# A change to a kernel

A Trainium2 kernel in raw Bass. Each change is traced through the code before it is run; then its result is given, and at the end why.

## The inputs

From the reference program:

~~~python
kernel_name = 'mk_xattn_ffn_d1_seqx_r4_77ce2e'
~~~

The reference program's inputs, by name, type and shape:

~~~text
x: float32 [16, 128, 512]
ctx_1024: float32 [16, 128, 256]
L0_xattn_Wq: float32 [512, 512]
L0_xattn_bq: float32 [512]
L0_xattn_Wk: float32 [256, 512]
L0_xattn_bk: float32 [512]
L0_xattn_Wv: float32 [256, 512]
L0_xattn_bv: float32 [512]
L0_xattn_Wkv_dca: float32 [256, 1024]
L0_xattn_bkv_dca: float32 [1024]
L0_xattn_qn_w: float32 [32]
L0_xattn_qn_b: float32 [32]
L0_xattn_kn_w: float32 [32]
L0_xattn_kn_b: float32 [32]
L0_xattn_kn_dca_w: float32 [32]
L0_xattn_kn_dca_b: float32 [32]
L0_xattn_Wo: float32 [512, 512]
L0_xattn_bo: float32 [512]
L0_ffn_kernel: float32 [512, 512]
L0_ffn_bias: float32 [512]
~~~

## The kernel

This version passes the check below. Parts that the changes do not touch are left out, as marked.

~~~python
from contextlib import ExitStack
import numpy as np
import concourse.bass as bass
from concourse import mybir
FP32 = mybir.dt.float32
FP32R = mybir.dt.float32r
FP16 = mybir.dt.float16
BF16 = mybir.dt.bfloat16
I32 = mybir.dt.int32
ALU = mybir.AluOpType
ACT = mybir.ActivationFunctionType
AX = mybir.AxisListType
class Batch:
    def __init__(self, const, reg=None):
        self.const, self.reg = const, reg
        self.parity = const % 2
    def back(self, n):
        return Batch(self.const - n, self.reg)
    def has(self, n):
        return self.reg is not None or self.const >= n
    def first(self):
        return self.reg is None and self.const == 0
    def second(self):
        return self.reg is None and self.const == 1
    def index(self):
        return self.const if self.reg is None else self.reg * 2 + self.const
    def scaled(self, n, k):
        if self.reg is None:
            return n * self.const + k
        return self.reg * (2 * n) + (n * self.const + k)
class Signal:
    def __init__(self, sem, per_batch=1, step=1):
        self.sem, self.n, self.step = sem, per_batch, step
    def of(self, batch, k=None):
        k = self.n if k is None else k
        return self.sem, batch.scaled(self.n * self.step, k * self.step)
class ParitySignal:
    def __init__(self, sems, step=16):
        self.sems, self.step = sems, step
    def sem(self, batch):
        return self.sems[batch.parity]
    def of(self, batch):
        return self.sems[batch.parity], self.step * (batch.const // 2 + 1)
def xattn_ffn(nc, x, ctx, Wq, bq, Wk, bk, Wv, bv, Wkv_dca, bkv_dca, qn_w, qn_b, kn_w, kn_b,
              kn_dca_w, kn_dca_b, Wo, bo, ffn_kernel, ffn_bias, out, dca_scratch, stack_scratch):
    B, T, D = x.shape
    CD = ctx.shape[2]
    DCA = 16
    MAIN = ctx.shape[1] - DCA
    H = 16
    HD = D // H
    P = 128
    XC, YC = D // P, CD // P
    G = 4
    HG = H // G
    VW = 2 * HD + 2
# ... lines 57 to 62 left out
    with ExitStack() as stack:
        def sb(name, shape, dt=FP32):
            return stack.enter_context(nc.sbuf_tensor(name, shape, dt))
        def signal(name, per_batch=1, step=1):
            return Signal(stack.enter_context(nc.semaphore(name)), per_batch, step)
        def parity_signal(name, step=16):
            return ParitySignal([stack.enter_context(nc.semaphore(f"{name}{p}")) for p in range(2)], step)
        bank = [stack.enter_context(nc.psum_tensor(f"bank{i}", [P, 512], FP32)) for i in range(8)]
        ident = sb("ident", [P, P])
# ... lines 72 to 81 left out
        head_mean = sb("head_mean", [P, 4, XC, H])
# ... lines 83 to 89 stand in the diff
        norm_w = sb("norm_w", [P, 6, HD])
# ... lines 91 to 103 left out
        fk_cols, fk_inv = sb("fk_cols", [P, 2, XC]), sb("fk_inv", [P, D])
        fk_int = sb("fk_int", [P, XC, D], BF16)
        fk_scale = sb("fk_scale", [P, D])
# ... lines 107 to 117 left out
        xT_hi, xT_lo = sb("xT_hi", [P, XC, P], FP32R), sb("xT_lo", [P, XC, P], FP32R)
# ... lines 119 to 122 left out
        q_sq, k_sq, q_n, k_n = (spent[1][:, i] for i in range(4))
# ... lines 124 to 134 left out
        k_raw = sb("k_raw", [P, 2, D])
        v_aug = sb("v_aug", [P, 2, H, VW])
        qk_ss, qk_small = sb("qk_ss", [P, 2, H]), sb("qk_small", [P, 6, 2, H])
        q_hi, q_lo = sb("q_hi", [P, XC, P], FP16), sb("q_lo", [P, XC, P], FP16)
        k_hi, k_lo = sb("k_hi", [P, XC, P], FP16), sb("k_lo", [P, XC, P], FP16)
        q_stack = sb("q_stack", [P, 2, HG, XC, P], FP16)
# ... lines 141 to 146 left out
        fk_abs, fk_mag = prob_store[:, 0], seg_out[:].rearrange("p a h s d -> p (a h s d)")
# ... lines 148 to 151 left out
        minus_half = sb("minus_half", [P, 1])
# ... lines 153 to 155 left out
        pool_steps, dve_steps = signal("pool_steps"), signal("dve_steps")
        bias_parted = signal("bias_parted")
        idents_made, tiles_made, sel_made = signal("idents_made"), signal("tiles_made"), signal("sel_made")
# ... lines 159 to 161 left out
        wd_centred, wkv_centred, wq_centred = signal("wd_centred"), signal("wkv_centred"), signal("wq_centred")
        kvdca_ready, kvdca_copied = signal("kvdca_ready"), signal("kvdca_copied")
        wkhi_ready, wqhi_ready, wvhi_ready, wohi_ready = (
            signal(n) for n in ("wkhi_ready", "wqhi_ready", "wvhi_ready", "wohi_ready"))
        wklo_ready, wqlo_ready, wvlo_ready, wolo_ready = (
            signal(n) for n in ("wklo_ready", "wqlo_ready", "wvlo_ready", "wolo_ready"))
# ... lines 168 to 171 left out
        dcat_ready, dcaT_ready, dcan_ready = signal("dcat_ready"), signal("dcaT_ready"), signal("dcan_ready")
        dcahi_ready, dcalo_ready = signal("dcahi_ready"), signal("dcalo_ready")
        bv_sum_ready = signal("bv_sum_ready")
        outb_ready, out_bias_ready = signal("outb_ready"), signal("out_bias_ready")
        fkabs_ready, fkT_ready = signal("fkabs_ready"), signal("fkT_ready")
        fcols_ready, fwide_ready = signal("fcols_ready"), signal("fwide_ready")
        fkscale_ready, fkint_ready, fbias_ready = signal("fkscale_ready"), signal("fkint_ready"), signal("fbias_ready")
# ... lines 179 to 182 left out
        kstack_in, qstack_in = parity_signal("kstack_in", 32), parity_signal("qstack_in", 64)
# ... lines 184 to 188 left out
        xhi_ready, xlo_ready = signal("xhi_ready"), signal("xlo_ready")
        k_ready, q_ready, v_ready = signal("k_ready"), signal("q_ready"), signal("v_ready")
        kraw_ready, qraw_ready, vaug_ready = signal("kraw_ready"), signal("qraw_ready"), signal("vaug_ready")
        ksq_ready, qsq_ready = signal("ksq_ready"), signal("qsq_ready")
        kss_ready, qss_ready = signal("kss_ready"), signal("qss_ready")
# ... lines 194 to 197 left out
        qn_ready, kn_ready = signal("qn_ready"), signal("kn_ready")
        qhi_ready, khi_ready = signal("qhi_ready"), signal("khi_ready")
        qlo_ready, klo_ready = signal("qlo_ready"), signal("klo_ready")
        dcacols_ready = signal("dcacols_ready", 2)
        qhi_put, qlo_put, k_put = signal("qhi_put", 1, 16), signal("qlo_put", 1, 16), signal("k_put", 2, 16)
        scores_ready = signal("scores_ready", G)
# ... lines 204 to 232 left out
        def run(engine, step, setup=None):
            setup = setup or {}
            for t in range(-3, B + 2):
                if t in setup:
                    setup[t]()
                step(*stages(t))
        @block.sync
        def _(sp):
# ... lines 241 to 257 left out
            for n, b in enumerate((bk, bv)):
# ... lines 259 to 265 stand in the diff
                     bias_parts[:, part])
# ... lines 267 to 273 left out
            def flat(t):
                return t.rearrange("p c n -> p (c n)")
# ... lines 276 to 278 left out
            def step(L, A, N, Bt, C, D):
# ... lines 280 to 285 left out
                if N is not None:
                    put = stack_scratch[N.parity]
                    pair = put.rearrange("w s (d g) n -> w (s d) (g n)", g=HG)
                    k_to, q_to = rows(k_stack[:, N.parity]), rows(q_stack[:, N.parity])
# ... lines 290 to 296 left out
                    sp.wait_ge(*dcacols_ready.of(N))
                    sp.dma_start(put[0, 1], flat(k_lo[:])).then_inc(k_put.sem, 16)
                    sp.wait_ge(*qhi_ready.of(N))
                    sp.dma_start(put[1, 0], flat(q_hi[:])).then_inc(qhi_put.sem, 16)
                    sp.wait_ge(*qlo_ready.of(N))
                    sp.dma_start(put[1, 1], flat(q_lo[:])).then_inc(qlo_put.sem, 16)
                    if N.has(2):
                        sp.wait_ge(*shifted_ready.of(N.back(2)))
# ... lines 305 to 311 stand in the diff
                                         ).then_inc(qstack_in.sem(N), 16)
                    if N.first():
                        sp.wait_ge(kvdca_ready.sem, 4)
                    if N.has(2):
                        sp.wait_ge(*xplus_ready.of(N.back(2)))
                    sp.dma_start(x_res[N.parity], x[N.index()]).then_inc(xres_loaded.sem(N), 16)
                    if N.first():
                        sp.wait_ge(kvdca_copied.sem, 4)
                        sp.dma_start(dca_scratch.rearrange("(j p) n -> p j n", p=P), kv_dca[:, :, 1]).then_inc(dca_stored.sem, 16)
                        sp.wait_ge(dca_stored.sem, 16)
                    if N.has(2):
                        sp.wait_ge(*pv_ready.of(N.back(2)))
                    sp.dma_start(v_aug[MAIN:P, N.parity, :, HD:2 * HD],
                                 dca_rows[N.index()].rearrange("p (h d) -> p h d", d=HD)
# ... lines 326 to 332 stand in the diff
        @block.gpsimd
        def _(pool):
            g = nc.gpsimd
            idents = (ident, ident16, identb)
            for t in idents:
                g.memset(t[:], 0.0).then_inc(pool_steps.sem, 1)
            pool.wait_ge(pool_steps.sem, 3)
            for t in idents:
                g.affine_select(out=t[:], in_=t[:], compare_op=ALU.not_equal, fill=1.0, base=0,
                                pattern=[[-1, P]], channel_multiplier=1).then_inc(idents_made.sem, 1)
# ... lines 343 to 362 stand in the diff
            def setup_rows():
                pool.wait_ge(norms_in.sem, 16 * 6)
                g.tensor_copy(norm_rows[:], norm_w[0:1].unsqueeze(3).to_broadcast([1, 6, HD, HG])
# ... lines 366 to 371 stand in the diff
            def step(L, A, N, Bt, C, D):
                def centred():
                    if C is not None:
# ... lines 375 to 378 left out
                        g.tensor_tensor(f_small[:, 6:7], f_small[:, 1:2], minus_half[:], ALU.pow
# ... lines 380 to 442 left out
                if Bt is not None:
# ... lines 444 to 448 left out
                    g.tensor_tensor(x_plus, x_res[Bt.parity], out_bias[:], ALU.add).then_inc(xplus_ready.sem, 1)
# ... lines 450 to 452 left out
                    combine(1)
# ... lines 454 to 460 stand in the diff
                    if L.has(2):
# ... lines 462 to 464 left out
                                    ).then_inc(xn_ready.sem, 1)
# ... lines 466 to 472 stand in the diff
            def copy(dst, src):
                return s.activation(dst, src, ACT.Copy)
            def load(into, dst, src):
                act.dma_start(dst, src).then_inc(into.sem, 16)
# ... lines 477 to 501 left out
            def setup_selectors():
                act.wait_ge(rows_selected.sem, 1)
                for seg, lo, hi in ((0, 0, MAIN), (1, MAIN, P)):
                    copy(sel[:, :, lo:hi], sel_rows[:].rearrange("p (h s) -> p h s", s=2)[:, :, seg:seg + 1]
                         .to_broadcast([P, H, hi - lo])).then_inc(sel_made.sem, 1)
# ... lines 507 to 510 left out
            def setup_columns_left():
                act.wait_ge(fkpair_ready.sem, 1)
                for c, into in ((2, prob_store[:, 1]), (3, fk_mag)):
                    s.activation(into, fk_raw[:, c], ACT.Abs).then_inc(fkmag_ready.sem, 1)
            def setup_squares():
                for j in range(2):
                    act.wait_ge(kvdca_ready.sem, j + 1)
                    copy(kv_dca[:, j, 0], bank[4 + j][:, :]).then_inc(kvdca_copied.sem, 1)
                act.wait_ge(kvdca_copied.sem, 2)
                s.activation(dca_sq[:], kv_dca[:, :, 0], ACT.Square).then_inc(dcasq_ready.sem, 1)
            def setup_values():
                for j in range(2):
                    act.wait_ge(kvdca_ready.sem, j + 3)
                    copy(kv_dca[:, j, 1], bank[7 - j][:, :]).then_inc(kvdca_copied.sem, 1)
            def setup_heads():
                act.wait_ge(dcass_ready.sem, 1)
                s.activation(dca_small[:, 1], dca_small[:, 0], ACT.Ln).then_inc(dcaln_ready.sem, 1)
                act.wait_ge(dcaln_ready.sem, 1)
                s.activation(dca_small[:, 2], dca_small[:, 1], ACT.Exp, scale=-0.5).then_inc(dcaexp_ready.sem, 1)
# ... lines 530 to 535 stand in the diff
                src = bank[4 + j][:, :]
                s.activation(kdca_hi[:, :, P * j:P * (j + 1)], src.rearrange("p (c n) -> p c n", n=P), ACT.Identity,
                             bias=affine[:, 5:6], scale=affine[:, 4:5]).then_inc(dcahi_ready.sem, 1)
                s.activation(dca_n[:, j], src, ACT.Identity, bias=affine[:, 5:6], scale=affine[:, 4:5]
# ... lines 540 to 553 stand in the diff
                    return t.rearrange("p c n -> p (c n)")
# ... lines 555 to 574 left out
                def high(hi, n, n_ready, keys, put, done):
                    act.wait_ge(*n_ready.of(N))
                    if N.has(1):
                        act.wait_ge(*put.of(N.back(1)))
                    copy(hi[:, :, 0:keys], n.rearrange("p (c n) -> p c n", n=P)[:, :, 0:keys]).then_inc(done.sem, 1)
                if N is not None:
# ... lines 581 to 587 stand in the diff
                    copy(v_aug[0:MAIN, N.parity, :, 0:HD],
                         bank[3][0:MAIN, :].rearrange("p (h d) -> p h d", d=HD)).then_inc(vaug_ready.sem, 1)
                if A is not None:
# ... lines 591 to 593 left out
                    copy(flat(yT_hi[:]), bank[1][:, 0:CD]).then_inc(yhi_ready.sem, 1)
                    act.wait_ge(*xT_ready.of(A))
                    if A.has(1):
                        act.wait_ge(*q_ready.of(A.back(1)))
                    copy(flat(xT_hi[:]), bank[0][:, :]).then_inc(xhi_ready.sem, 1)
                    if A.first():
# ... lines 600 to 617 stand in the diff
                        act.wait_ge(*kt_ready.of(A.back(2)))
# ... lines 619 to 626 stand in the diff
                if A is not None:
                    act.wait_ge(*q_ready.of(A))
# ... lines 629 to 642 stand in the diff
                    act.wait_ge(*frnd_ready.of(C))
                    if C.has(1):
                        act.wait_ge(*fT_ready.of(C.back(1)))
                    s.activation(f_int[:], f_rnd, ACT.Identity, bias=minus_round[:, 0:1]).then_inc(fint_ready.sem, 1)
                if Bt is not None:
                    expo(3)
                if C is not None:
# ... lines 650 to 652 left out
                    copy(flat(f_intT[:]), bank[1][:, :].bitcast(BF16)[:, 0:P * XC]).then_inc(fintT_ready.sem, 1)
                if A is not None:
                    act.wait_ge(*qraw_ready.of(A))
# ... lines 656 to 669 stand in the diff
                        act.wait_ge(*result_ready.of(D.back(1)))
                    s.activation(f_u, f_yr, ACT.Relu, bias=minus_round[:, 0:1]).then_inc(u_ready.sem, 1)
# ... lines 672 to 677 left out
                if Bt is not None:
                    act.wait_ge(*cT_ready.of(Bt))
# ... lines 680 to 686 stand in the diff
            count = [0]
            def link(ins):
                count[0] += 1
                ins.then_inc(dve_steps.sem, 1)
                dve.wait_ge(dve_steps.sem, count[0])
# ... lines 692 to 757 left out
            def setup_squares():
                dve.wait_ge(dcasq_ready.sem, 1)
                link(v.tensor_reduce(dca_ss[:], dca_sq[:].rearrange("p j (h d) -> p j h d", d=HD), AX.X, ALU.add))
                v.tensor_scalar(dca_small[:, 0], dca_ss[:], 1.0 / HD, HEAD_EPS, ALU.mult, ALU.add
                                ).then_inc(dcass_ready.sem, 1)
# ... lines 763 to 771 left out
            def setup_scales():
                dve.wait_ge(dcaexp_ready.sem, 1)
                link(newton(1, dca_small[:, 0], dca_small[:, 2], dca_small[:, 3]))
                link(newton(2, dca_small[:, 3], dca_small[:, 2], dca_small[:, 4]))
                link(newton(3, dca_small[:, 4], dca_small[:, 2], dca_small[:, 5]))
            def setup_dca(j):
                v.tensor_tensor(head_inner(dca_t[:, j]), by_head(kv_dca[:, j, 0]), wide(dca_small[:, 5, j]), ALU.mult
                                ).then_inc(dcat_ready.sem, 1)
            def setup_pairs():
                dve.wait_ge(fkmag_ready.sem, 2)
                v.tensor_tensor(fk_abs, prob_store[:, 0], prob_store[:, 1], ALU.max).then_inc(fkpair_ready.sem, 1)
            def setup_columns():
                dve.wait_ge(fkmag_ready.sem, 4)
                link(v.tensor_tensor(fk_abs, prob_store[:, 0], prob_store[:, 1], ALU.max))
# ... lines 786 to 792 stand in the diff
                dve.wait_ge(outb_ready.sem, 1)
                dve.wait_ge(bo_in.sem, 16)
                v.tensor_tensor(out_bias[:], bank[7][:, :], bo_row[:], ALU.add).then_inc(out_bias_ready.sem, 1)
            def setup_ffn_bias():
                dve.wait_ge(fb_in.sem, 16)
                link(v.tensor_reduce(fb_stat[:, 0:1], fb_row[:], AX.X, ALU.max, apply_absolute_value=True))
                link(v.tensor_scalar(fb_stat[:, 1:2], fb_stat[:, 0:1], TINY, 1.0 / QMAX, ALU.max, ALU.mult))
                link(v.reciprocal(fb_stat[:, 2:3], fb_stat[:, 1:2]))
                link(v.tensor_scalar(fb_row[:], fb_row[:], fb_stat[:, 2:3], ROUND, ALU.mult, ALU.add))
                v.tensor_scalar(fb_row[:], fb_row[:], ROUND, fb_stat[:, 1:2], ALU.subtract, ALU.mult
                                ).then_inc(fbias_ready.sem, 1)
            def setup_ffn(half):
                dve.wait_ge(fkscale_ready.sem, 2)
                rows = slice(XC // 2 * half, XC // 2 * (half + 1))
                inverse = fk_inv[:].unsqueeze(1).to_broadcast([P, XC // 2, D])
                link(v.tensor_tensor(fk_raw[:, rows], fk_raw[:, rows], inverse, ALU.mult))
                v.tensor_scalar(fk_int[:, rows], fk_raw[:, rows], ROUND, ROUND, ALU.add, ALU.subtract
                                ).then_inc(fkint_ready.sem, 1)
# ... lines 811 to 827 left out
            def step(L, A, N, Bt, C, D):
# ... lines 829 to 849 left out
                def flat(t):
                    return t.rearrange("p c n -> p (c n)")
                def low_part(lo, hi, src, hi_ready, lo_used, batch, done):
                    dve.wait_ge(*hi_ready.of(batch))
                    if batch.has(1):
                        dve.wait_ge(*lo_used.of(batch.back(1)))
                    v.tensor_tensor(flat(lo[:]), src, flat(hi[:]).bitcast(FP32), ALU.subtract).then_inc(done.sem, 1)
# ... lines 857 to 866 stand in the diff
                    if b.has(1):
# ... lines 868 to 871 left out
                def head_products(b):
# ... lines 873 to 885 left out
                    v.tensor_tensor(head_inner(q_t), by_head(q_raw[:, b.parity]), wide(qk_small[:, 5, 0]), ALU.mult
                                    ).then_inc(qt_ready.sem, 1)
                if N is not None and not N.second():
                    head_means(N)
                if C is not None:
                    low_part(cT_lo, cT_hi, bank[6][:, :], chi_ready, attn_ready, C, clo_ready)
# ... lines 892 to 904 stand in the diff
                if Bt is not None:
# ... lines 906 to 908 left out
                    v.tensor_copy(max_parts[:, 0:2 * H], flat(neg_max[:])).then_inc(maxhi_ready.sem, 1)
# ... lines 910 to 923 stand in the diff
# ... lines 924 to 929 left out
                    v.tensor_tensor(x1[:, C.const % 4], bank[7][:, :], x_plus, ALU.add).then_inc(x1_ready.sem, 1)
                if C is not None:
# ... lines 932 to 934 left out
                    v.bn_stats(f_stat[:], x1[:, C.const % 4]).then_inc(ln2_steps.sem, 1)
                if C is not None:
# ... lines 937 to 939 left out
# ... lines 940 to 946 stand in the diff
# ... lines 947 to 955 left out
                if L is not None:
# ... lines 957 to 959 left out
                    v.bn_stats(x_stat[:], x_in[:, L.parity]).then_inc(ln1_steps.sem, 1)
# ... lines 961 to 974 stand in the diff
                    v.tensor_reduce(f_small[:, 7:8], f_cent, AX.X, ALU.max, apply_absolute_value=True
# ... lines 976 to 986 left out
                if C is not None:
# ... lines 988 to 1003 stand in the diff
# ... lines 1004 to 1016 left out
        def _(pe):
            mm, tr = nc.tensor.matmul, nc.tensor.transpose
            def split_product(dst, xT_h, xT_l, w_h, w_l, chunks, bias, m, bias_loaded=False):
                first = chunks[0] == 0
                end = xT_h.shape[1] - 1
                for c in chunks:
                    for a, w in ((xT_h, w_h), (xT_h, w_l), (xT_l, w_h)):
                        last = mm(dst, a[:, c, 0:m], w[:, c, :], start=first,
                                  stop=bias is None and c == end and a is xT_l)
                        first = False
# ... lines 1027 to 1033 stand in the diff
                pe.wait_ge(dca_in.sem, 16 * 2)
                for j in range(2):
                    for c in range(YC):
                        last = tr(bank[7][:, P * (YC * j + c):P * (YC * j + c + 1)], y_dca[:, j, P * c:P * (c + 1)],
                                  ident[:])
                last.then_inc(ydcaT_ready.sem, 1)
            def setup_keys():
                pe.wait_ge(ydcaT_copied.sem, 1)
                pe.wait_ge(wd_centred.sem, 1)
# ... lines 1043 to 1050 stand in the diff
                    for c in range(YC):
                        last = mm(bank[7 - j][:, :], y_dcaT[:, j, c, :], wd_raw[:, c, 1, :], start=c == 0, stop=c == YC - 1)
                    last.then_inc(kvdca_ready.sem, 1)
            def setup_columns():
                pe.wait_ge(rows_made.sem, 1)
                for n in range(6):
                    mm(bank[6][:, n:n + 1], norm_rows[0:1, n].rearrange("a d g -> a (d g)"), ident[0:1, 0:1],
                       start=True, stop=True)
                pe.wait_ge(bv_in.sem, 16 * 3)
                tr(bank[6][:, 8:16], bv_rows[:], ident[0:8, 0:8]).then_inc(gcols_ready.sem, 1)
            def setup_dca(j):
                pe.wait_ge(dcat_ready.sem, j + 1)
# ... lines 1063 to 1084 stand in the diff
                last.then_inc(outb_ready.sem, 1)
            def step(L, A, N, Bt, C, D):
                def scores(gr):
# ... lines 1088 to 1092 left out
                    for h in range(HG):
                        last = mm(bank[4 + gr % 2][:, P * h:P * (h + 1)], q_stack[:, b.parity, h, gr],
                                  k_stack[:, b.parity, h, gr], start=True, stop=True)
                    last.then_inc(scores_ready.sem, 1)
                def shifted(gr):
                    if gr >= 2:
                        pe.wait_ge(*probs_ready.of(Bt, gr - 1))
                    for h in range(HG):
# ... lines 1101 to 1103 left out
                        last = mm(at, sel[:, hh], maxT[:], start=False, stop=True)
                    last.then_inc(shifted_ready.sem, 1)
                def weigh(gr):
                    pe.wait_ge(*probs_ready.of(Bt, gr + 1))
                    if gr == 0:
                        pe.wait_ge(*vdca_loaded.of(Bt))
                        pe.wait_ge(*vaug_ready.of(Bt))
                        pe.wait_ge(*maxT_ready.of(Bt))
# ... lines 1112 to 1118 stand in the diff
                        pe.wait_ge(*seg_ready.of(Bt, gr - 1))
                    for h in range(HG):
                        last = mm(bank[6 + gr % 2][:, VW * h:VW * (h + 1)], probs[:, gr % 2, h],
                                  v_aug[:, Bt.parity, HG * gr + h], start=True, stop=True)
                    last.then_inc(pv_ready.sem, 1)
# ... lines 1124 to 1132 stand in the diff
                    pe.wait_ge(*xn_ready.of(A))
                    if C is not None and C.has(1):
                        pe.wait_ge(*z_ready.of(C.back(1)))
                    elif A.has(1):
                        pe.wait_ge(*xlo_ready.of(A.back(1)))
                    for c in range(XC):
                        last = tr(bank[0][:, P * c:P * (c + 1)], x_norm[:, p, P * c:P * (c + 1)], ident[:])
# ... lines 1140 to 1152 left out
                if N is not None:
# ... lines 1154 to 1159 stand in the diff
                    last.then_inc(kT_ready.sem, 1)
                    pe.wait_ge(*qt_ready.of(N))
                    pe.wait_ge(*qraw_ready.of(N))
                    for c in range(XC):
# ... lines 1164 to 1181 stand in the diff
                        pe.wait_ge(*vaug_ready.of(N))
                    split_product(bank[3][0:MAIN, :], yT_hi, yT_lo, wk_hi, wk_lo, range(YC), bias_split[:, 1], MAIN,
# ... lines 1184 to 1187 left out
                if A is not None:
                    if A.first():
                        pe.wait_ge(wqlo_ready.sem, 1)
                    pe.wait_ge(*xhi_ready.of(A))
                    pe.wait_ge(*xlo_ready.of(A))
# ... lines 1193 to 1212 stand in the diff
                    weigh(1)
# ... lines 1214 to 1216 left out
                if C is not None:
# ... lines 1218 to 1220 left out
                    for c in range(XC):
                        last = tr(bank[1][:, :].bitcast(BF16)[:, P * c:P * (c + 1)], f_int[:, P * c:P * (c + 1)], identb[:])
# ... lines 1223 to 1225 left out
                if C is not None:
# ... lines 1227 to 1229 left out
                    for c in range(XC):
# ... lines 1231 to 1242 stand in the diff
                    for c in range(XC):
                        last = tr(bank[6][:, P * c:P * (c + 1)],
                                  ctx_out[:, HG * c:HG * (c + 1)].rearrange("p h d -> p (h d)"), ident[:])
                    last.then_inc(cT_ready.sem, 1)
                if A is not None:
                    if A.first():
                        pe.wait_ge(wvlo_ready.sem, 2)
# ... lines 1250 to 1268 left out
    stacks = nc.dram_tensor("stack_scratch", (2, 2, 2, 128, 512), FP16, kind="Internal").ap()
# ... lines 1270 to 1272 left out
~~~

## The check

Each version is built for the chip and then run in the instruction-level simulator with its race detector on. The run must end, and the outputs must be finite and agree with the reference within bounds. A version can fail by a data race, a semaphore race, a deadlock, NaN or inf, wrong values, a read of memory that it has not written, or a refusal by the build. The simulator fills memory that was never written with NaN and refuses most reads of bytes that still belong to an earlier tile.

## Change 1, to the kernel above

~~~diff
--- before.py
+++ after.py
@@ -83,7 +83,7 @@
         prob_store = sb("prob_store", [P, 2, D])
         bias_heads, bias_mean = sb("bias_heads", [3 * H, HD]), sb("bias_mean", [3 * H, 1])
         bias_parts = sb("bias_parts", [3 * H, 3, HD], BF16)
-        bias_split = sb("bias_split", [P, 3, D], BF16)
+        bias_split = sb("bias_split", [3, 3, D], BF16)
         ones3 = sb("ones3", [P, P], BF16)
         norm_rows = sb("norm_rows", [1, 6, HD, HG])
         affine = sb("affine", [P, 6])
@@ -259,7 +259,7 @@
                 load(bv_in, bv_rows[2 * n:2 * n + 2].rearrange("c (h d) -> c h d", d=HD),
                      b.rearrange("(c h s d) -> c h s d", c=2, s=2, d=HD)[:, :, 1])
             load(bv_in, bv_rows[4:8, :], bkv_dca[D:2 * D].rearrange("(c n) -> c n", n=P))
-            sp.wait_ge(tiles_made.sem, 6)
+            sp.wait_ge(tiles_made.sem, 5)
             sp.wait_ge(bias_parted.sem, 1)
             for part in range(3):
                 load(bias_split_ready, bias_split[part:part + 1].rearrange("a b (h d) -> a (b h) d", d=HD),
@@ -305,7 +305,7 @@
                     sp.wait_ge(*k_put.of(N))
                     for copy in range(2):
                         sp.dma_start(k_to[2 * HD * copy:2 * HD * (copy + 1)], pair[0]).then_inc(kstack_in.sem(N), 16)
-                    for part in range(2):
+                    for part in range(0 if N.first() else 2):
                         sp.wait_ge(*(qhi_put, qlo_put)[part].of(N))
                         for slot in (2 * part, 2 * part + 1):
                             sp.dma_start(q_to[HD * slot:HD * (slot + 1)], pair[1, HD * part:HD * (part + 1)]
@@ -326,7 +326,7 @@
                                  ).then_inc(vdca_loaded.sem(N), 16)
                 if D is not None and D.has(1):
                     store(D.back(1))
-            sp.wait_ge(tiles_made.sem, 8)
+            sp.wait_ge(tiles_made.sem, 7)
             run(sp, step)
             store(Batch(B - 1))
             sp.wait_ge(stored.sem, 16 * B)
@@ -343,20 +343,19 @@
             g.memset(ones3[:], 0.0).then_inc(pool_steps.sem, 1)
             pool.wait_ge(pool_steps.sem, 4)
             g.memset(ones3[0:3, :], 1.0).then_inc(tiles_made.sem, 1)
-            g.memset(bias_split[:], 0.0).then_inc(tiles_made.sem, 1)
+            g.memset(v_aug[:], 0.0).then_inc(pool_steps.sem, 1)
+            g.memset(minus_half[:], -0.5).then_inc(tiles_made.sem, 1)
             g.memset(minus_round[:], -ROUND).then_inc(tiles_made.sem, 1)
             g.memset(max_parts[:], 0.0).then_inc(tiles_made.sem, 1)
-            g.memset(minus_half[:], -0.5).then_inc(tiles_made.sem, 1)
             g.memset(qk_ss[:], 1.0).then_inc(tiles_made.sem, 1)
+            pool.wait_ge(pool_steps.sem, 5)
+            g.memset(v_aug[:, :, :, 2 * HD + 1:VW], 1.0).then_inc(pool_steps.sem, 1)
+            pool.wait_ge(pool_steps.sem, 6)
+            g.memset(v_aug[0:MAIN, :, :, 2 * HD + 1:VW], 0.0).then_inc(tiles_made.sem, 1)
+            g.memset(v_aug[0:MAIN, :, :, 2 * HD:2 * HD + 1], 1.0).then_inc(tiles_made.sem, 1)
             def blocks(t):
                 return t.rearrange("p (c n) -> p c n", n=P)
-            def setup_values():
-                g.memset(v_aug[:], 0.0).then_inc(pool_steps.sem, 1)
-                pool.wait_ge(pool_steps.sem, 5)
-                g.memset(v_aug[:, :, :, 2 * HD + 1:VW], 1.0).then_inc(pool_steps.sem, 1)
-                pool.wait_ge(pool_steps.sem, 6)
-                g.memset(v_aug[0:MAIN, :, :, 2 * HD + 1:VW], 0.0).then_inc(tiles_made.sem, 1)
-                g.memset(v_aug[0:MAIN, :, :, 2 * HD:2 * HD + 1], 1.0).then_inc(tiles_made.sem, 1)
+            def setup_selected():
                 pool.wait_ge(idents_made.sem, 3)
                 g.tensor_tensor(sel_rows[:], identb[:, 0:2 * H], identb[:, 2 * H:4 * H], ALU.add
                                 ).then_inc(rows_selected.sem, 1)
@@ -366,6 +365,7 @@
                               ).then_inc(rows_made.sem, 1)
             def low_values():
                 pool.wait_ge(wvhi_ready.sem, 2)
+                pool.wait_ge(wd_centred.sem, 1)
                 for n in range(2):
                     g.tensor_tensor(value_half(wv_lo[:], n), value_heads(n), value_half(wv_hi[:].bitcast(FP32), n),
                                     ALU.subtract).then_inc(wvlo_ready.sem, 1)
@@ -454,7 +454,7 @@
                 if L is not None:
                     p = L.parity
                     if L.first():
-                        pool.wait_ge(tiles_made.sem, 6)
+                        pool.wait_ge(tiles_made.sem, 5)
                     pool.wait_ge(*ln1_steps.of(L))
                     g.tensor_tensor(x_small[:, 2:3], x_small[:, 1:2], minus_half[:], ALU.pow
                                     ).then_inc(ln1_rstd.sem, 1)
@@ -466,7 +466,7 @@
                 if Bt is not None:
                     combine(2)
                     combine(3)
-            run(pool, step, {-2: setup_values})
+            run(pool, step, {-2: setup_selected})
         @block.scalar
         def _(act):
             s = nc.scalar
@@ -530,6 +530,15 @@
             def setup_wo():
                 act.wait_ge(wo_in.sem, 16)
                 copy(wo_hi[:], wo_raw[:]).then_inc(wohi_ready.sem, 1)
+            def read_first_queries():
+                first = Batch(0)
+                pair = stack_scratch[0].rearrange("w s (d g) n -> w (s d) (g n)", g=HG)
+                q_to = q_stack[:, 0].rearrange("p g c n -> p (g c n)")
+                for part in range(2):
+                    act.wait_ge(*(qhi_put, qlo_put)[part].of(first))
+                    for slot in (2 * part, 2 * part + 1):
+                        act.dma_start(q_to[HD * slot:HD * (slot + 1)], pair[1, HD * part:HD * (part + 1)]
+                                      ).then_inc(qstack_in.sem(first), 16)
             def setup_dca(j):
                 act.wait_ge(affine_ready.sem, 2)
                 act.wait_ge(dcaT_ready.sem, j + 1)
@@ -540,14 +549,22 @@
                              ).then_inc(dcan_ready.sem, 1)
             def setup_ffn():
                 act.wait_ge(fwide_ready.sem, 1)
-                copy(fk_scale[:], bank[6][:, :]).then_inc(fkscale_ready.sem, 1)
-                copy(fk_inv[:], bank[7][:, :]).then_inc(fkscale_ready.sem, 1)
+                copy(fk_scale[:], bank[0][:, :]).then_inc(fkscale_ready.sem, 1)
+                copy(fk_inv[:], bank[1][:, :]).then_inc(fkscale_ready.sem, 1)
             def step(L, A, N, Bt, C, D):
                 def rsqrt(ln_at, exp_at, src, sig_in, ln_sig, exp_sig, batch, k):
                     act.wait_ge(*sig_in.of(batch, k))
                     s.activation(ln_at, src, ACT.Ln).then_inc(ln_sig.sem, 1)
                     act.wait_ge(*ln_sig.of(batch))
                     s.activation(exp_at, ln_at, ACT.Exp, scale=-0.5).then_inc(exp_sig.sem, 1)
+                def squared_keys():
+                    act.wait_ge(*kraw_ready.of(A))
+                    if A.first():
+                        act.wait_ge(wklo_ready.sem, 2)
+                        act.wait_ge(wvlo_ready.sem, 2)
+                    if A.has(1):
+                        act.wait_ge(*kss_ready.of(A.back(1)))
+                    s.activation(k_sq[0:MAIN], k_raw[0:MAIN, A.parity], ACT.Square).then_inc(ksq_ready.sem, 1)
                 def heads(b):
                     rsqrt(qk_small[:, 1], qk_small[:, 2], qk_small[:, 0], head_steps, head_ln, head_exp, b, 1)
                 def flat(t):
@@ -581,7 +598,7 @@
                     if not N.second():
                         heads(N)
                     if N.first():
-                        act.wait_ge(tiles_made.sem, 8)
+                        act.wait_ge(tiles_made.sem, 7)
                     act.wait_ge(*v_ready.of(N))
                     if N.has(2):
                         act.wait_ge(*pv_ready.of(N.back(2)))
@@ -600,18 +617,22 @@
                         setup_keys()
                         setup_weights()
                 if N is not None:
+                    if N.first():
+                        setup_dca(0)
                     normed(kT_ready, 6, MAIN, 2, k_n, kn_ready, klo_ready)
                     normed(qT_ready, 2, P, 0, q_n, qn_ready, qlo_ready)
                     high(k_hi, k_n, kn_ready, MAIN, k_put, khi_ready)
+                if Bt is not None and Bt.first():
+                    high(q_hi, q_n, qn_ready, P, qhi_put, qhi_ready)
                 if Bt is not None:
                     act.wait_ge(*maxP_ready.of(Bt))
                     if Bt.has(1):
                         act.wait_ge(*shifted_ready.of(Bt.back(1)))
                     copy(maxT[:], bank[1][:, :].bitcast(BF16)[:, 0:P]).then_inc(maxT_ready.sem, 1)
-                if N is not None:
+                if N is not None and not (Bt is not None and Bt.first()):
                     high(q_hi, q_n, qn_ready, P, qhi_put, qhi_ready)
                     if N.first():
-                        setup_dca(0)
+                        setup_columns_left()
                 if A is not None:
                     act.wait_ge(*k_ready.of(A))
                     if A.has(2):
@@ -619,8 +640,12 @@
                     copy(k_raw[0:MAIN, A.parity], bank[3][0:MAIN, :]).then_inc(kraw_ready.sem, 1)
                     if A.first():
                         setup_squares()
-                        setup_selectors()
+                        squared_keys()
                         setup_columns()
+                        setup_heads()
+                if N is not None and N.first():
+                    read_first_queries()
+                    setup_dca(1)
                 if Bt is not None:
                     expo(0)
                     expo(1)
@@ -629,14 +654,8 @@
                     if A.has(2):
                         act.wait_ge(*qt_ready.of(A.back(2)))
                     copy(q_raw[:, A.parity], bank[2][:, :]).then_inc(qraw_ready.sem, 1)
-                if A is not None:
-                    act.wait_ge(*kraw_ready.of(A))
-                    if A.first():
-                        act.wait_ge(wklo_ready.sem, 2)
-                        act.wait_ge(wvlo_ready.sem, 2)
-                    if A.has(1):
-                        act.wait_ge(*kss_ready.of(A.back(1)))
-                    s.activation(k_sq[0:MAIN], k_raw[0:MAIN, A.parity], ACT.Square).then_inc(ksq_ready.sem, 1)
+                if A is not None and not A.first():
+                    squared_keys()
                 if Bt is not None:
                     expo(2)
                 if C is not None:
@@ -656,14 +675,12 @@
                     if A.has(1):
                         act.wait_ge(*qss_ready.of(A.back(1)))
                     s.activation(q_sq, q_raw[:, A.parity], ACT.Square).then_inc(qsq_ready.sem, 1)
-                    if A.first():
-                        setup_columns_left()
                 if N is not None and N.first():
                     heads(A)
-                    setup_dca(1)
+                    setup_wo()
                     setup_values()
                     setup_ffn()
-                    setup_wo()
+                    setup_selectors()
                 if D is not None:
                     act.wait_ge(*yrnd_ready.of(D))
                     if D.has(1):
@@ -680,7 +697,7 @@
                     if Bt.has(1):
                         act.wait_ge(*attn_ready.of(Bt.back(1)))
                     copy(flat(cT_hi[:]), bank[6][:, :]).then_inc(chi_ready.sem, 1)
-            run(act, step, {-1: setup_heads})
+            run(act, step)
         @block.vector
         def _(dve):
             v = nc.vector
@@ -786,7 +803,7 @@
                 v.tensor_tensor(fk_abs, prob_store[:, 0], fk_mag, ALU.max).then_inc(fkabs_ready.sem, 1)
             def setup_maxima():
                 dve.wait_ge(fkT_ready.sem, 1)
-                link(v.tensor_reduce(fk_cols[:, 0], bank[7][:, :].rearrange("p (c n) -> p c n", n=P), AX.X, ALU.max))
+                link(v.tensor_reduce(fk_cols[:, 0], bank[0][:, :].rearrange("p (c n) -> p c n", n=P), AX.X, ALU.max))
                 link(v.tensor_scalar(fk_cols[:, 0], fk_cols[:, 0], TINY, 1.0 / QMAX, ALU.max, ALU.mult))
                 v.reciprocal(fk_cols[:, 1], fk_cols[:, 0]).then_inc(fcols_ready.sem, 1)
             def setup_output():
@@ -857,10 +874,16 @@
                 def sum_squares(n, rows, sq, sq_ready, done):
                     dve.wait_ge(*sq_ready.of(A))
                     if A.first():
-                        dve.wait_ge(tiles_made.sem, 6)
+                        dve.wait_ge(tiles_made.sem, 5)
                     if A.has(1):
                         dve.wait_ge(*head_steps.of(A.back(1), 1))
                     v.tensor_reduce(qk_ss[0:rows, n], grouped(sq[0:rows]), AX.X, ALU.add).then_inc(done.sem, 1)
+                def low_query():
+                    dve.wait_ge(*qn_ready.of(N))
+                    dve.wait_ge(*qhi_ready.of(N))
+                    if N.has(1):
+                        dve.wait_ge(*qlo_put.of(N.back(1)))
+                    v.tensor_tensor(flat(q_lo[:]), q_n, flat(q_hi[:]), ALU.subtract).then_inc(qlo_ready.sem, 1)
                 def head_means(b):
                     dve.wait_ge(*qss_ready.of(b))
                     dve.wait_ge(*kss_ready.of(b))
@@ -892,13 +915,19 @@
                 if N is not None and not N.second():
                     if N.first():
                         setup_scales()
+                        setup_dca(0)
                     head_products(N)
                     if N.first():
-                        setup_dca(0)
+                        setup_dca(1)
+                        setup_pairs()
+                if Bt is not None and Bt.first():
+                    setup_ffn_bias()
                 if A is not None:
                     low_part(yT_lo, yT_hi, bank[1][:, 0:CD], yhi_ready, v_ready, A, ylo_ready)
                     if A.first():
                         setup_queries()
+                if Bt is not None and Bt.first():
+                    low_part(xT_lo, xT_hi, bank[0][:, :], xhi_ready, q_ready, A, xlo_ready)
                 if Bt is not None:
                     maxima(2)
                     maxima(3)
@@ -910,14 +939,16 @@
                     dve.wait_ge(*maxhi_ready.of(Bt))
                     v.tensor_tensor(max_parts[:, 2 * H:4 * H], flat(neg_max[:]), max_parts[:, 0:2 * H], ALU.subtract
                                     ).then_inc(maxlo_ready.sem, 1)
+                if A is not None and not (Bt is not None and Bt.first()):
+                    low_part(xT_lo, xT_hi, bank[0][:, :], xhi_ready, q_ready, A, xlo_ready)
                 if A is not None:
-                    low_part(xT_lo, xT_hi, bank[0][:, :], xhi_ready, q_ready, A, xlo_ready)
                     if A.first():
                         low_queries()
                         setup_norms()
                         setup_affine()
-                        setup_pairs()
+                        setup_squares()
                 if Bt is not None and Bt.first():
+                    low_query()
                     low_output()
                     setup_ffn(0)
                 if C is not None:
@@ -940,7 +971,6 @@
                     v.tensor_scalar(f_small[:, 1:2], f_mv[:, 1:2], LN_EPS, None, ALU.add).then_inc(ln2_steps.sem, 1)
                 if C is not None and C.first():
                     setup_ffn(1)
-                    setup_ffn_bias()
                 if D is not None:
                     dve.wait_ge(*zs_ready.of(D))
                     if D.first():
@@ -961,14 +991,10 @@
                 if D is not None:
                     dve.wait_ge(*yscale_steps.of(D, 2))
                     v.reciprocal(f_small[:, 13:14], row_scale(D)).then_inc(yscale_steps.sem, 1)
-                if N is not None:
-                    dve.wait_ge(*qn_ready.of(N))
-                    dve.wait_ge(*qhi_ready.of(N))
-                    if N.has(1):
-                        dve.wait_ge(*qlo_put.of(N.back(1)))
-                    v.tensor_tensor(flat(q_lo[:]), q_n, flat(q_hi[:]), ALU.subtract).then_inc(qlo_ready.sem, 1)
+                if N is not None and not N.second():
+                    low_query()
                     if N.first():
-                        setup_dca(1)
+                        setup_output()
                         setup_columns()
                 if C is not None:
                     dve.wait_ge(*fcent_ready.of(C))
@@ -988,16 +1014,12 @@
                     dve.wait_ge(*ln2_rstd.of(C))
                     v.tensor_tensor(f_small[:, 10:11], f_small[:, 9:10], f_small[:, 6:7], ALU.mult
                                     ).then_inc(ln2_steps.sem, 1)
-                if Bt is not None and Bt.first():
-                    setup_output()
                 if D is not None and D.has(1):
                     finish(D.back(1))
                 if Bt is not None:
                     normalise(0)
                     normalise(1)
                 if A is not None:
-                    if A.first():
-                        setup_squares()
                     sum_squares(1, MAIN, k_sq, ksq_ready, kss_ready)
                 if Bt is not None:
                     normalise(2)
@@ -1027,7 +1049,7 @@
                 if bias is not None and chunks[-1] == end:
                     if bias_loaded:
                         pe.wait_ge(bias_split_ready.sem, 48)
-                    last = mm(dst, ones3[:, 0:m], bias, start=False, stop=True)
+                    last = mm(dst, ones3[0:3, 0:m], bias, start=False, stop=True)
                 return last
             pe.wait_ge(idents_made.sem, 3)
             def setup_transposed():
@@ -1043,8 +1065,9 @@
                 for j in range(2):
                     for c in range(YC):
                         mm(bank[4 + j][:, :], y_dcaT[:, j, c, :], wd_raw[:, c, 0, :], start=c == 0, stop=False)
-                    mm(bank[4 + j][:, :], ones3[:], bias_split[:, 2], start=False, stop=True).then_inc(kvdca_ready.sem, 1)
+                    mm(bank[4 + j][:, :], ones3[0:3, :], bias_split[:, 2], start=False, stop=True).then_inc(kvdca_ready.sem, 1)
             def setup_values():
+                pe.wait_ge(out_bias_ready.sem, 1)
                 for j in range(2):
                     if j:
                         pe.wait_ge(*kn_ready.of(Batch(0)))
@@ -1063,22 +1086,21 @@
                 for c in range(XC):
                     last = tr(bank[4 + j][:, P * c:P * (c + 1)], dca_t[:, j, P * c:P * (c + 1)], ident[:])
                 last.then_inc(dcaT_ready.sem, 1)
-            def setup_ffn():
+            def setup_columns_wide():
                 pe.wait_ge(fkabs_ready.sem, 1)
-                pe.wait_ge(kvdca_copied.sem, 4)
                 for c in range(XC):
-                    last = tr(bank[7][:, P * c:P * (c + 1)], fk_abs[:, P * c:P * (c + 1)], ident[:])
+                    last = tr(bank[0][:, P * c:P * (c + 1)], fk_abs[:, P * c:P * (c + 1)], ident[:])
                 last.then_inc(fkT_ready.sem, 1)
+            def setup_scales():
                 pe.wait_ge(fcols_ready.sem, 1)
-                pe.wait_ge(bv_sum_ready.sem, 1)
                 for n in range(2):
                     for c in range(XC):
-                        last = tr(bank[6 + n][:, P * c:P * (c + 1)],
+                        last = tr(bank[n][:, P * c:P * (c + 1)],
                                   fk_cols[:, n, c:c + 1].to_broadcast([P, P]), ident[:])
                 last.then_inc(fwide_ready.sem, 1)
             def setup_output():
                 pe.wait_ge(wo_in.sem, 16)
-                pe.wait_ge(fkscale_ready.sem, 2)
+                pe.wait_ge(bv_sum_ready.sem, 1)
                 for c in range(XC):
                     last = mm(bank[7][:, :], bv_sum[:, c:c + 1].to_broadcast([P, P]), wo_raw[:, c, :],
                               start=c == 0, stop=c == XC - 1)
@@ -1112,7 +1134,7 @@
                         if N is not None:
                             pe.wait_ge(*kn_ready.of(N))
                     if gr == 1 and Bt.first():
-                        pe.wait_ge(out_bias_ready.sem, 1)
+                        pe.wait_ge(kvdca_copied.sem, 4)
                     if gr == 1 and Bt.has(1):
                         pe.wait_ge(*x1_ready.of(Bt.back(1)))
                     if gr >= 2:
@@ -1124,9 +1146,13 @@
                 if Bt is not None:
                     if Bt.first():
                         pe.wait_ge(sel_made.sem, 2)
+                if N is not None and N.first():
+                    setup_output()
                 if A is not None:
                     p = A.parity
                     pe.wait_ge(*y_loaded.of(A))
+                    if A.const == 2:
+                        pe.wait_ge(fkscale_ready.sem, 2)
                     for c in range(YC):
                         last = tr(bank[1][:, P * c:P * (c + 1)], y_in[:, p, P * c:P * (c + 1)], ident[:])
                     last.then_inc(yT_ready.sem, 1)
@@ -1154,6 +1180,7 @@
                     if N.first():
                         pe.wait_ge(affine_ready.sem, 2)
                         pe.wait_ge(bv_sum_ready.sem, 1)
+                        setup_dca(0)
                     pe.wait_ge(*kt_ready.of(N))
                     for c in range(XC):
                         last = tr(bank[6][:, P * c:P * c + MAIN], k_t[0:MAIN, P * c:P * (c + 1)], ident[0:MAIN, 0:MAIN])
@@ -1164,18 +1191,20 @@
                         last = tr(bank[2][:, P * c:P * (c + 1)], q_t[:, P * c:P * (c + 1)], ident[:])
                     last.then_inc(qT_ready.sem, 1)
                     if N.first():
-                        setup_dca(0)
-                if Bt is not None:
+                        setup_dca(1)
+                def transposed_maxima():
                     pe.wait_ge(*maxhi_ready.of(Bt))
                     pe.wait_ge(*maxlo_ready.of(Bt))
                     if A is not None:
                         pe.wait_ge(*yhi_ready.of(A))
                         pe.wait_ge(*ylo_ready.of(A))
                     tr(bank[1][:, :].bitcast(BF16)[:, 0:P], max_parts[:], identb[:]).then_inc(maxP_ready.sem, 1)
+                if Bt is not None and not Bt.first():
+                    transposed_maxima()
                 if A is not None:
                     if A.first():
                         pe.wait_ge(wklo_ready.sem, 2)
-                        pe.wait_ge(tiles_made.sem, 6)
+                        pe.wait_ge(tiles_made.sem, 5)
                     pe.wait_ge(*yhi_ready.of(A))
                     pe.wait_ge(*ylo_ready.of(A))
                     if N is not None:
@@ -1193,20 +1222,26 @@
                     if N is not None:
                         pe.wait_ge(*qn_ready.of(N))
                     split_product(bank[2][:, :], xT_hi, xT_lo, wq_hi, wq_lo, range(XC // 2), bias_split[:, 0], P)
-                if Bt is not None:
+                def first_shifted():
                     pe.wait_ge(*maxT_ready.of(Bt))
                     pe.wait_ge(*max_ready.of(Bt))
                     shifted(0)
                     shifted(1)
+                if Bt is not None and Bt.first():
+                    transposed_maxima()
+                if Bt is not None and not Bt.first():
+                    first_shifted()
                 if A is not None:
                     if A.first():
                         pe.wait_ge(wqlo_ready.sem, 2)
                     split_product(bank[2][:, :], xT_hi, xT_lo, wq_hi, wq_lo, range(XC // 2, XC), bias_split[:, 0], P
                                   ).then_inc(q_ready.sem, 1)
                 if N is not None and N.first():
-                    setup_dca(1)
+                    setup_columns_wide()
                     setup_values()
-                    setup_ffn()
+                    setup_scales()
+                if Bt is not None and Bt.first():
+                    first_shifted()
                 if Bt is not None:
                     weigh(0)
                     shifted(2)
@@ -1231,12 +1266,12 @@
                         last = mm(bank[0][:, :], f_intT[:, c, :], fk_int[:, c, :], start=c == 0, stop=c == XC - 1)
                     last.then_inc(ffn_ready.sem, 1)
                 if N is not None:
+                    if N.first():
+                        pe.wait_ge(dcan_ready.sem, 2)
                     pe.wait_ge(*kstack_in.of(N))
                     pe.wait_ge(*qstack_in.of(N))
                     scores(0)
                     scores(1)
-                    if N.first():
-                        setup_output()
                 if Bt is not None:
                     pe.wait_ge(*ctx_ready.of(Bt))
                     pe.wait_ge(*seg_ready.of(Bt))
~~~

### Trace

1. Hunks in diff order.
- `bias_split` goes from [P,3,D] to [3,3,D]; its memset is removed, and the bias matmuls take `ones3[0:3, ...]`.
- `tiles_made` is renumbered (6 to 5, 8 to 7); the `v_aug` memsets move ahead of Pool's `run`.
- SP skips the batch 0 `q_stack` reads; ACT does them in `read_first_queries`.
- `low_values` waits also for `wd_centred`.
- ACT: `setup_dca(0)` and `(1)`, `squared_keys`, `setup_heads`, `setup_columns_left`, `setup_wo` and `setup_selectors` move; `setup_ffn` reads banks 0 and 1.
- DVE: `setup_squares`, `setup_pairs`, `setup_ffn_bias`, `setup_output`, `low_query` and the xT low part move; `setup_maxima` reads bank 0.
- PE: `setup_output`, `setup_dca`, the fk transposes (banks 0, 1), `transposed_maxima` and `first_shifted` move; waits on `dcan_ready`, `fkscale_ready`, `kvdca_copied` and `out_bias_ready` are added.

2. Bias operand. Three DMAs write rows `bias_split[part:part+1]`, part 0 to 2, which covers all three partitions of the new tile. The matmul contracts over `ones3[0:3, 0:m]` and `bias_split[:, k]`, both starting at partition 0 with K=3. Rows 3 to 127 formerly added zero, so the sum is the same. `ones3` is set by the first `tiles_made` increment, and SP waits for 5 before the loads that raise `bias_split_ready`. No NaN row is read.

3. `tiles_made`. Order now: ones3 1, minus_half 2, minus_round 3, max_parts 4, qk_ss 5, v_aug zero 6, v_aug one 7. Waits for 5 cover all the small tiles; waits for 7 cover `v_aug`. `pool_steps` runs 3, 4, 5 (`v_aug` zeroed), 6 (column 65), and each dependent memset waits. The last two memsets touch columns 65 and 64, which are disjoint. Every printed wait is at most 7.

4. Steps, by `run` and the first-batch guards: t=-2 has A=0; t=-1 has A=1, N=0; t=0 has A=2, N=1, Bt=0. `low_query` runs for N=0 in the `not N.second()` block and for N=1 in the `Bt.first()` block, once each. ACT's `high(q_hi...)` likewise: N=1 goes through the new block and the old one is excluded. xT low: A=2 in the early block, others in the later one. No duplicate or gap.

5. t=-2, ACT against DVE. ACT now waits for `dcass_ready` in `setup_heads` before it reaches `q_ready`. DVE gives it in `setup_squares`, after the xT low part, `low_queries`, `setup_norms` and `setup_affine`. The xT low part needs `xhi_ready`, issued earlier on ACT; `dcasq_ready` comes from ACT's `setup_squares`, also earlier. ACT's `setup_columns` precedes `setup_heads`, so a wait of `setup_affine` on its activations would be met. `squared_keys` keeps both low-weight waits (2 and 2). The producer of `wd_centred` is left out, but PE's `setup_keys` already needs it. Nothing printed closes a cycle.

6. t=-1, dca. DVE issues `setup_dca(0)`, products, `setup_dca(1)`, so `dcat_ready` reaches 2 early. PE writes bank 4, then kT and qT, then bank 5. The old contents were copied by ACT before the Square, which DVE awaited before `dcat_ready`. ACT reads the results behind `dcaT_ready` 1 and 2. Scores later reuse banks 4 and 5; `pe.wait_ge(dcan_ready.sem, 2)` follows ACT's last read of each. That closes the bank hazard.

7. Can `read_first_queries` hang ACT? It waits `qhi_put` 16 and `qlo_put` 16. SP issues these after `sp.wait_ge(*dcacols_ready.of(N))`, value 2. Batch 0's columns come from the first block, since 16 DCA columns per batch put batches 0 to 7 in j=0. ACT runs `setup_dca(0)` before, but `setup_dca(1)` right after `read_first_queries`. If the column copy waited for j=1, ACT would hang. Those copy lines are left out; the printed split shows only that batch 0's data needs j=0. `qlo_ready` needs DVE `low_query`, which needs ACT's `q_hi`, already issued. No printed line makes a cycle.

8. `qstack_in`, parity 0. ACT adds 4 times 16 = 64, the value PE awaits for batch 0. SP's adds for batch 2 follow `shifted_ready` of batch 0, which lies after PE's wait for 64, so the two sources cannot be confused. The next `put[1, 0]` on parity 0 follows `qhi_ready` of batch 2, which ACT issues after `expo` of batch 0 and hence after scores and these reads.

9. Output bias and values. PE `setup_output` writes bank 7 at the head of t=-1, after `ydcaT_copied`. DVE reads it after `low_query` and raises `out_bias_ready`; PE `setup_values` waits for that before overwriting bank 7. DVE then runs `setup_columns`, needing `fkmag_ready` 4; ACT's `setup_columns_left` stands just after `q_hi` and needs only `fkpair_ready`, raised by DVE before `low_query`. PE's `fkabs_ready` wait is therefore met.

10. Banks 0 and 1. `setup_columns_wide` writes bank 0 after the q product awaited `xhi_ready` and `xlo_ready` for A=1. `setup_scales` waits `fcols_ready`, after DVE's read of bank 0; bank 1's y data was released by `yhi_ready` and `ylo_ready`. At A=2, `pe.wait_ge(fkscale_ready.sem, 2)` stands before the bank 1 transposes and so before bank 0 too. The race suspected there does not exist.

11. Bank 6 at t=0: kT for N=1 overwrites the value product that ACT copies in `setup_values`. PE waited `fkscale_ready` 2 and `sel_made` 2, both incremented later on ACT, a strict FIFO queue by the Trainium skill's PSUM page; each increment is attached to a completing instruction. Bank 7 in `weigh(1)` has `kvdca_copied` 4 in addition.

12. t=0 order. PE does the k product, half of q, `transposed_maxima`, the rest of q, then `first_shifted`. DVE does yT low and xT low before maxima(2), so PE's q half is not blocked by them. ACT reaches the maxT copy after `q_hi` and waits `maxP_ready`; PE needs before it only `qn_ready`, `xhi_ready`, `yhi_ready` and the maxima, all issued earlier on their engines. `kraw` follows maxT on ACT, and PE's next bank 3 use is later. `low_query` for N=1 comes after `maxlo_ready`; nothing before `maxP_ready` needs it.

13. Weighed: the riskiest new accesses are ACT's batch 0 reads into `q_stack`, closed by the `qhi_put` and `qlo_put` waits and by PE's wait for 64. The remaining doubt is the unprinted wait behind `dcacols_ready` (step 7), which could give a deadlock. Reused banks 0, 1, 4, 5, 6 and 7 each have an ordering line. The forecast is a pass.

Verdict before the run: it passes the check (chance of passing: 71 in 100).

### Result

The version passed the check. It also gave the right result on a Trainium2 chip.

## Why change 1 passed

A near version failed with a data race:

~~~text
PsumBankConflict: PSUM bank conflict (core 0): Activation READ(bank5) and the earlier PE WRITE(bank5) both use PSUM bank 5, partitions 0-31, and nothing orders them: the earlier instruction is PE instruction #119 and engine Activation is only synchronized with PE instructions through #111.
Prior Instruction I-4473 :  PE Matmult out=[dt.float32@bank5_set+384:[[512, 128], [1, 128]]] in=[dt.float16@k_stack_set+1664:[[4096, 128], [1, 128]], dt.float16@q_stack_set+1664:[[4096, 128], [1, 128]]] start_tensor_calc=True stop_tensor_calc=True tile_size=(128, 128) tile_position=(0, 0)  update:S[scores_ready]++1
[cut]
~~~

From that version to this one:

~~~diff
--- before.py
+++ after.py
@@ -646,4 +646,5 @@
                 if N is not None and N.first():
                     read_first_queries()
+                    setup_dca(1)
                 if Bt is not None:
                     expo(0)
@@ -680,5 +681,4 @@
                     setup_values()
                     setup_ffn()
-                    setup_dca(1)
                     setup_selectors()
                 if D is not None:
@@ -1267,4 +1267,6 @@
                     last.then_inc(ffn_ready.sem, 1)
                 if N is not None:
+                    if N.first():
+                        pe.wait_ge(dcan_ready.sem, 2)
                     pe.wait_ge(*kstack_in.of(N))
                     pe.wait_ge(*qstack_in.of(N))
~~~

The easiest place to break was PSUM bank 5. ACT's `setup_dca(1)` reads it as `bank[4 + j]`, and PE's first `scores(1)` overwrites it.

`pe.wait_ge(dcan_ready.sem, 2)` holds the scores back. `dcan_ready` rises once per `setup_dca`, on the second activation that reads the bank, so 2 means both banks have been read. ACT now issues `setup_dca(1)` right after `read_first_queries()`.

The near version lacked that wait, and ACT read the bank only after `setup_ffn()`. Its message names a PE write at `bank5_set+384`, with `k_stack_set+1664`. That is gr=1, h=3 (3·512+128=1664, 3·128=384), the last matmul of `scores(1)` for an even batch. The ACT reader is not named, but the two versions differ only in where ACT runs `setup_dca(1)` and in PE's wait on `dcan_ready`, which points to that read. The wait alone, or the move alone, was not run.

In the old kernel ACT ran `setup_dca(1)` before `setup_values()`, and PE's `setup_ffn` waited `kvdca_copied` for 4 before the scores. This change moves that wait to `weigh(1)`, after them.

The rule, from the message and the Trainium skill's PSUM page: two engines' accesses to one bank and quadrant must be ordered, reads included. The chip result was also right.

The trace in hindsight. Step 6 decided it, with the exact wait that the near version lacked. It did not note that the old `kvdca_copied` guard had moved behind the scores.

Step 12 is false in "needs before it only `qn_ready`, `xhi_ready`, `yhi_ready` and the maxima": PE also waits there for `ylo_ready` and `xlo_ready`, and for N=1 `kt_ready` and `qt_ready`. DVE issues both low parts before `maxima(2)`, so no cycle follows.

Step 7 rested on left-out column copies behind `dcacols_ready`; the pass shows that no hang arises from them. Step 2 named no line by which `setup_keys` is ordered after the bias loads; the pass found no race there. The remaining counts, 64 on `qstack_in` and 7 on `tiles_made`, recount correctly.

To carry over. When a setup read of a PSUM bank or a shared wait is moved, find the next access to that bank on another engine, reads included, and check that it is still ordered after the last read, as by a wait on an increment attached to that read or to a later compute instruction of its engine.
